# Two half-weighted top-1 expert FFN passes around gated decaying-scan attention

A Trainium2 kernel in raw Bass, and a series of changes to it. Each change is traced through the code, then its result is given.

The kernel normalises 2048 token rows, routes each to one of 8 experts, runs the expert FFN over 23 tiles of 128 slots, adds a gated decaying-scan attention, and then runs a second routed FFN (pass `k` is 0 or 1). Each engine runs its own instruction stream, and counted semaphores, mostly one per pass, order every buffer that passes between them. In `ffn`, Pool gathers token rows into the ring `xg`, the tensor engine runs `turn`, `up` and `down`, the scalar engine applies the ReLU in `hidden`, and the vector engine runs `fetch_x`, `fetch_w1` and `finish`. Ring buffers have `RING` slots, while `hid`, `psT`, `psH` and `psY` alternate between two halves by the parity of the tile. The slot weights come from `slot_weights`, which multiplies `lane_oh` by `tile_w` into `psR`, and Pool scatters the weighted rows into `out` by an accumulating DMA.

## The inputs

The reference program's inputs, by name, type and shape:

~~~text
L0_attn_x: float32 [4, 512, 128]
L0_attn_Wq: float32 [128, 128]
L0_attn_Wv: float32 [128, 128]
L0_attn_Wo: float32 [128, 128]
L0_attn_Wg: float32 [128, 128]
L0_attn_beta: float32 [16]
L0_attn_ln_gamma: float32 [128]
L0_attn_ln_beta: float32 [128]
L0_ffn_w_router: float32 [128, 8]
L0_ffn_w1: float32 [8, 128, 512]
L0_ffn_b1: float32 [8, 512]
L0_ffn_w2: float32 [8, 512, 128]
L0_ffn_b2: float32 [8, 128]
~~~

## The kernel

This version passes the check below.

~~~python
from contextlib import ExitStack
import concourse.bass as bass
from concourse import mybir
ALU = mybir.AluOpType
ACT = mybir.ActivationFunctionType
AX_X = mybir.AxisListType.X
F32 = mybir.dt.float32
F16 = mybir.dt.float16
I32 = mybir.dt.int32
P = 128
H = 128
T = 2048
NT = T // P
SEQ = 512
NG = T // SEQ
TG = SEQ // P
E = 8
F = 512
FC = F // P
NJ = NT + E - 1
RING = 6
W1C = F + FC
EPS = 1e-5
ROUTE_FIRST = False
WARM = [10, 16, 16, 4, 0, 2, 10]
W_SCALE = 4096.0
ROUND = 1.5 * 2.0 ** 23
C_ID, C_TRI, C_ONE, C_CENTER, C_IOTA, C_DEC, C_MASK, C_TOK = 0, 128, 256, 384, 512, 640, 648, 776
C_LANE = C_TOK + NT
C_ROUND = C_LANE + 1
C_SHARE = C_ROUND + 1 + E
C_END = C_SHARE + P
A_Q, A_V, A_G, A_O, A_GAMMA, A_BETA, A_DECAY, A_ROUTER = 0, 128, 256, 384, 512, 513, 514, 515
A_END = A_ROUTER + E
def program(nc, x, w1, w2, b2, attn, const, out):
    with ExitStack() as ctx:
        def sb(name, shape, dt=F32):
            return ctx.enter_context(nc.sbuf_tensor(name, shape, dt))
        def bank(name):
            return ctx.enter_context(nc.psum_tensor(name, [P, 512], F32))
        def sem(name):
            return ctx.enter_context(nc.semaphore(name))
        def sems(name, n):
            return [sem(f"{name}{i}") for i in range(n)]
        xn_dram = nc.dram_tensor("xn_rows", [T + P, H], F32, kind="Internal").ap()
        xn_rows = xn_dram[0:T, :].rearrange("(t p) h -> p t h", p=P)
        x_rows = x.rearrange("(t p) h -> p t h", p=P)
        out_rows = out.rearrange("(t p) h -> p t h", p=P)
        X = sb("X", [P, NT, H])
        XN = sb("XN", [P, NT, H])
        XT = sb("XT", [P, NG, SEQ])
        W1 = sb("W1", [P, E, W1C])
        W2 = sb("W2", [P, E, FC * H])
        B2 = sb("B2", [P, E, H])
        AW = sb("AW", [P, A_END])
        CST = sb("CST", [P, C_END])
        ident = CST[:, C_ID:C_ID + P]
        bns = sb("bns", [P, TG, 6])
        mv = sb("mv", [P, NT, 2])
        vare = sb("vare", [P, NT])
        rstd = sb("rstd", [P, NT])
        neg_half = sb("neg_half", [P, TG])
        nmr = sb("nmr", [P, NT])
        nmean = sb("nmean", [P, NT])
        router = sb("router", [P, E])
        logits = sb("logits", [P, NT, E])
        rmax = sb("rmax", [P, NT])
        z = sb("z", [P, NT, E])
        ez = sb("ez", [P, NT, E])
        ssum = sb("ssum", [P, NT])
        prob = sb("prob", [P, NT])
        half_w = sb("half_w", [P, NT])
        w_rest = sb("w_rest", [P, NT])
        w_parts = sb("w_parts", [P, NT, 3], F16)
        tile_w = sb("tile_w", [P, NT, 3, NJ], F16)
        w_sum = sb("w_sum", [P, NJ])
        w_of_slot = sb("w_of_slot", [P, NJ])
        key = sb("key", [P, NT, E])
        kmax = sb("kmax", [P, NT])
        oh = sb("oh", [P, E, NT])
        cnt = sb("cnt", [P, E])
        run = sb("run", [P, E, NT])
        part = sb("part", [P, 2 * E, NT])
        tiles = sb("tiles", [P, 1 + E])
        ends = sb("ends", [P, 1 + E])
        base = sb("base", [P, E])
        slot = sb("slot", [P, NT])
        slot_i = sb("slot_i", [P, NT], I32)
        lane_i = sb("lane_i", [P, NT], I32)
        tile_i = sb("tile_i", [P, NT], I32)
        idle = sb("idle", [P, 512], F16)
        lane_oh = sb("lane_oh", [P, NT, P], F16)
        tile_oh = sb("tile_oh", [P, NT, NJ], F16)
        tile_tok = sb("tile_tok", [P, NT, NJ], F16)
        unused = sb("unused", [P, NJ])
        row_of_slot = sb("row_of_slot", [P, NJ], I32)
        past = sb("past", [P, NJ, E])
        exp_f = sb("exp_f", [P, NJ])
        expert_of_tile = sb("expert_of_tile", [P, NJ], I32)
        xg = sb("xg", [P, RING, H])
        xgt = sb("xgt", [P, RING, P])
        w1c = sb("w1c", [P, RING, W1C])
        hid = sb("hid", [P, 2, F])
        yb = sb("yb", [P, 2, H])
        ys = sb("ys", [P, RING, H])
        decay_t = sb("decay_t", [P, 1])
        decay = sb("decay", [P, 1])
        decay_row = sb("decay_row", [P, SEQ])
        gb_half = sb("gb_half", [P, 2])
        state = sb("state", [P, 2, SEQ])
        yq = sb("yq", [P, 2, SEQ])
        th = sb("th", [P, 2, SEQ])
        gate2 = sb("gate2", [P, 2, SEQ])
        sq = sb("sq", [P, 2, SEQ])
        dg = sb("dg", [P, 2, SEQ])
        wo_gamma = sb("wo_gamma", [P, H])
        wo_beta = sb("wo_beta", [P, H])
        vary = sb("vary", [P, 2, TG])
        rstd_y = sb("rstd_y", [P, 2, TG])
        psT = [bank("psT0"), bank("psT1")]
        psH = [bank("psH0"), bank("psH1")]
        psY = [bank("psY0"), bank("psY1")]
        psR = bank("psR")
        psX = bank("psX")
        psV, psQ, psG, psD = psH[0], psH[1], psY[0], psY[1]
        def logit_bank(k, g):
            return (psH + psY)[g] if k == 0 else psT[g % 2]
        x_in = sems("x_in", NG)
        w1_in, w2_in, b2_in, aw_in, cst_in = sem("w1_in"), sem("w2_in"), sem("b2_in"), sem("aw_in"), sem("cst_in")
        order = sem("order")
        nh_set, idle_sb = sem("nh_set"), sem("idle_sb")
        var_sb, rstd_sb, xn_sb = sems("var_sb", 3), sems("rstd_sb", 3), sems("xn_sb", 3)
        xt_ps, xt_sb = sems("xt_ps", 3), sems("xt_sb", 3)
        logit_ps, z_sb, ez_sb, cnt_sb = sems("logit_ps", 2), sems("z_sb", 2), sems("ez_sb", 2), sems("cnt_sb", 2)
        pref_ps, hot_sb, row_ps, row_sb = sems("pref_ps", 2), sems("hot_sb", 2), sems("row_ps", 2), sems("row_sb", 2)
        exp_sb, xn_out = sems("exp_sb", 2), sems("xn_out", 2)
        logit_sb = sems("logit_sb", 2)
        pow_sb, spare_out, rw_ps, rw_sb = sem("pow_sb"), sem("spare_out"), sem("rw_ps"), sem("rw_sb")
        xg_in = [sems(f"xg_in{k}_", RING) for k in range(2)]
        y_out = [sems(f"y_out{k}_", RING) for k in range(2)]
        stream_out = sems("stream_out", 2)
        x_back = sems("x_back", NG)
        oht_sb, tok_sb = sems("oht_sb", 2), sems("tok_sb", 2)
        w_hot, w_ps, b_sb = sems("w_hot", 2), sems("w_ps", 2), sems("b_sb", 2)
        xg_ps, xg_sb, w1_sb, h_ps = sems("xg_ps", 2), sems("xg_sb", 2), sems("w1_sb", 2), sems("h_ps", 2)
        h_sb, y_ps, y_sb = sems("h_sb", 2), sems("y_ps", 2), sems("y_sb", 2)
        dt_sb = sem("dt_sb")
        v_ps, q_ps, g_ps, scan_sb, yq_sb = sem("v_ps"), sem("q_ps"), sem("g_ps"), sem("scan_sb"), sem("yq_sb")
        d_ps, th_sb, gate_sb, sq_sb, dg_sb = sem("d_ps"), sem("th_sb"), sem("gate_sb"), sem("sq_sb"), sem("dg_sb")
        beta_ps = sem("beta_ps")
        vy_ps, o_ps, vy_sb, ry_sb, x2_sb = sem("vy_ps"), sem("o_ps"), sem("vy_sb"), sem("ry_sb"), sem("x2_sb")
        def place(q, r):
            return q + r // RING, r % RING
        def ring_total(r):
            return 16 * len(range(r, NJ, RING))
        block = ctx.enter_context(nc.Block())
        @block.sync
        def _(sp):
            for g in range(NG):
                sp.dma_start(X[:, g * TG:(g + 1) * TG, :], x_rows[:, g * TG:(g + 1) * TG, :]).then_inc(x_in[g], 16)
                if g == 0:
                    sp.dma_start(CST[:, :], const).then_inc(cst_in, 16)
                    sp.dma_start(AW[:, :], attn).then_inc(aw_in, 16)
            sp.dma_start(W1[:, :, :].rearrange("p e n -> p (e n)"), w1).then_inc(w1_in, 16)
            sp.wait_ge(cst_in, 16)
            sp.dma_start(xn_dram[T:T + P, :], ident).then_inc(spare_out, 16)
            def store_xn(k, g):
                sp.wait_ge(xn_sb[2 * k], g + 1)
                sp.dma_start(xn_rows[:, g * TG:(g + 1) * TG, :],
                             XN[:, g * TG:(g + 1) * TG, :]).then_inc(xn_out[k], 16)
            def store_stream(k, g):
                sp.dma_start(out_rows[:, g * TG:(g + 1) * TG, :],
                             X[:, g * TG:(g + 1) * TG, :]).then_inc(stream_out[k], 16)
            for g in range(NG):
                store_xn(0, g)
                if g < NG - 1:
                    store_stream(0, g)
            sp.dma_start(W2[:, :, :].rearrange("p e n -> p (e n)"), w2).then_inc(w2_in, 16)
            sp.wait_ge(xg_in[0][1], 16)
            store_stream(0, NG - 1)
            sp.dma_start(B2[:, :, :].rearrange("p e n -> p (e n)"), b2.partition_broadcast(P)).then_inc(b2_in, 16)
            for r in range(RING):
                sp.wait_ge(y_out[0][r], ring_total(r))
            for g in range(NG):
                sp.dma_start(X[:, g * TG:(g + 1) * TG, :], out_rows[:, g * TG:(g + 1) * TG, :]).then_inc(x_back[g], 16)
            for g in range(NG):
                sp.wait_ge(x2_sb, g + 1)
                store_stream(1, g)
                store_xn(1, g)
            for r in range(RING):
                sp.wait_ge(y_out[1][r], ring_total(r))
        @block.gpsimd
        def _(pool):
            nc.gpsimd.memset(neg_half[:, :], -0.5).then_inc(nh_set, 1)
            pool.wait_ge(nh_set, 1)
            def rsqrt_x(n, g):
                c = slice(g * TG, (g + 1) * TG)
                pool.wait_ge(var_sb[n], g + 1)
                nc.gpsimd.tensor_tensor(rstd[:, c], vare[:, c], neg_half[:, :], ALU.pow).then_inc(pow_sb, 1)
                pool.wait_ge(pow_sb, n * NG + g + 1)
                nc.gpsimd.tensor_tensor(nmr[:, c], nmean[:, c], rstd[:, c], ALU.mult).then_inc(rstd_sb[n], 1)
            def rsqrt_y(b):
                pool.wait_ge(vy_sb, b + 1)
                nc.gpsimd.tensor_tensor(rstd_y[:, b % 2, :], vary[:, b % 2, :], neg_half[:, :],
                                        ALU.pow).then_inc(ry_sb, 1)
            def tile_tokens(k):
                pool.wait_ge(oht_sb[k], 1)
                nc.gpsimd.tensor_tensor(tile_tok[:, :, :], tile_oh[:, :, :],
                                        CST[:, C_TOK:C_TOK + NT].unsqueeze(2).broadcast_to([P, NT, NJ]),
                                        ALU.mult).then_inc(tok_sb[k], 1)
                for a in range(3):
                    last = nc.gpsimd.tensor_tensor(tile_w[:, :, a, :], tile_oh[:, :, :],
                                                   w_parts[:, :, a].unsqueeze(2).broadcast_to([P, NT, NJ]), ALU.mult)
                last.then_inc(w_hot[k], 1)
            def ffn(k):
                tile_tokens(k)
                pool.wait_ge(row_sb[k], 1)
                pool.wait_ge(xn_out[k], 16 * NG)
                def gather(j):
                    if j >= RING:
                        pool.wait_ge(xg_ps[k], j - RING + 1)
                    pool.indirect_dma_start(out=xg[:, j % RING, :], out_offset=None, in_=xn_dram,
                                            in_offset=bass.IndirectOffsetOnAxis(ap=row_of_slot[:, j:j + 1], axis=0)
                                            ).then_inc(xg_in[k][j % RING], 16)
                for j in range(RING):
                    gather(j)
                for j in range(NJ):
                    pool.wait_ge(y_sb[k], j + 1)
                    if j == 0:
                        pool.wait_ge(stream_out[k], 16 * NG)
                    pool.indirect_dma_start(out=out, in_=ys[:, j % RING, :], in_offset=None,
                                            out_offset=bass.IndirectOffsetOnAxis(ap=row_of_slot[:, j:j + 1], axis=0),
                                            bounds_check=T - 1, oob_is_err=False, compute_op=ALU.add
                                            ).then_inc(y_out[k][j % RING], 16)
                    if j + RING < NJ:
                        gather(j + RING)
            for g in range(NG):
                rsqrt_x(0, g)
            pool.wait_ge(spare_out, 16)
            ffn(0)
            for g in range(NG):
                rsqrt_x(1, g)
            for b in range(NG):
                rsqrt_y(b)
                rsqrt_x(2, b)
            ffn(1)
        @block.scalar
        def _(act):
            def evacuate(n, g):
                act.wait_ge(xt_ps[n], g + 1)
                nc.scalar.copy(XT[:, g, :], psT[g % 2][:, :]).then_inc(xt_sb[n], 1)
            def softmax_exp(k):
                act.wait_ge(z_sb[k], 1)
                nc.scalar.activation(ez[:, :, :], z[:, :, :], ACT.Exp).then_inc(ez_sb[k], 1)
            def normalise(n, g):
                act.wait_ge(rstd_sb[n], g + 1)
                for t in range(g * TG, (g + 1) * TG):
                    last = nc.scalar.activation(XN[:, t, :], X[:, t, :], ACT.Identity, scale=rstd[:, t:t + 1],
                                                bias=nmr[:, t:t + 1])
                last.then_inc(xn_sb[n], 1)
            def hidden(k, j, r):
                u = r % 2
                act.wait_ge(h_ps[k], j + 1)
                act.wait_ge(w1_sb[k], j + 1)
                for c in range(FC):
                    nc.scalar.activation(hid[:, u, c * P:(c + 1) * P], psH[u][:, c * P:(c + 1) * P], ACT.Relu,
                                         bias=w1c[:, r, F + c:F + c + 1]).then_inc(h_sb[k], 1)
            def ffn(k):
                with act.Fori(0, NJ // RING) as q:
                    for r in range(RING):
                        hidden(k, q * RING + r, r)
                for j in range(NJ - NJ % RING, NJ):
                    hidden(k, j, j % RING)
            def tanh_gate(b):
                act.wait_ge(g_ps, b + 1)
                nc.scalar.activation(th[:, b % 2, :], psG[:, :], ACT.Tanh, scale=0.5).then_inc(th_sb, 1)
            def square(b):
                act.wait_ge(d_ps, b + 1)
                nc.scalar.activation(sq[:, b % 2, :], psD[:, :], ACT.Square).then_inc(sq_sb, 1)
            act.wait_ge(aw_in, 16)
            nc.scalar.activation(decay_t[:, :], AW[:, A_DECAY:A_DECAY + 1], ACT.Tanh, scale=0.5).then_inc(dt_sb, 1)
            evacuate(0, 0)
            evacuate(0, 1)
            normalise(0, 0)
            evacuate(0, 2)
            evacuate(0, 3)
            for g in range(1, NG):
                normalise(0, g)
            softmax_exp(0)
            ffn(0)
            normalise(1, 0)
            evacuate(1, 0)
            normalise(1, 1)
            evacuate(1, 1)
            tanh_gate(0)
            square(0)
            normalise(1, 2)
            tanh_gate(1)
            evacuate(1, 2)
            normalise(1, 3)
            for b in range(NG):
                if b + 1 < NG:
                    square(b + 1)
                if b + 2 < NG:
                    tanh_gate(b + 2)
                evacuate(2, b)
                if b + 3 < NG:
                    evacuate(1, b + 3)
                normalise(2, b)
            softmax_exp(1)
            ffn(1)
        @block.tensor
        def _(pe):
            def keep_warm(n, bank_):
                for _ in range(n):
                    nc.tensor.matmul(bank_[:, :], idle[:, 0:P], idle[:, :], start=True, stop=True)
            def transpose_x(n, g, bank_read=None):
                pe.wait_ge(*((x_in[g], 16), (xn_sb[1], g + 1), (x2_sb, g + 1))[n])
                source = XN if n == 1 else X
                if bank_read:
                    pe.wait_ge(*bank_read)
                for i in range(TG):
                    last = nc.tensor.transpose(psT[g % 2][:, i * P:(i + 1) * P], source[:, g * TG + i, :], ident)
                last.then_inc(xt_ps[n], 1)
            def route(k, g):
                pe.wait_ge(xt_sb[2 * k], g + 1)
                for i in range(TG):
                    last = nc.tensor.matmul(logit_bank(k, g)[:, i * E:(i + 1) * E], XT[:, g, i * P:(i + 1) * P],
                                            router[:, :], start=True, stop=True)
                last.then_inc(logit_ps[k], 1)
            def slot_table(k):
                keep_warm(WARM[5], psR)
                pe.wait_ge(cnt_sb[k], 1)
                nc.tensor.matmul(psX[:, 0:E], CST[:, C_TRI:C_TRI + P], cnt[:, :], start=True, stop=True)
                nc.tensor.matmul(psX[:, E:2 * E], CST[:, C_SHARE:C_SHARE + P], cnt[:, :],
                                 start=True, stop=True).then_inc(pref_ps[k], 1)
                keep_warm(WARM[6], psR)
                pe.wait_ge(hot_sb[k], 1)
                pe.wait_ge(tok_sb[k], 1)
                for t in range(NT):
                    last = nc.tensor.matmul(psX[:, 2 * E:2 * E + NJ], lane_oh[:, t, :], tile_tok[:, t, :],
                                            start=(t == 0), stop=(t == NT - 1))
                last.then_inc(row_ps[k], 1)
            def slot_weights(k):
                pe.wait_ge(w_hot[k], 1)
                for t in range(NT):
                    last = nc.tensor.matmul(psR[:, 0:3 * NJ], lane_oh[:, t, :],
                                            tile_w[:, t, :, :].rearrange("p a j -> p (a j)"),
                                            start=(t == 0), stop=(t == NT - 1))
                last.then_inc(w_ps[k], 1)
            def turn(k, q, r):
                q, r = place(q, r)
                pe.wait_ge(xg_in[k][r], q * 16 + 16)
                nc.tensor.transpose(psT[r % 2][:, 0:P], xg[:, r, :], ident).then_inc(xg_ps[k], 1)
            def up(k, q, r):
                q, r = place(q, r)
                j, u = q * RING + r, r % 2
                pe.wait_ge(w1_sb[k], j + 1)
                pe.wait_ge(xg_sb[k], j + 1)
                for c in range(FC):
                    last = nc.tensor.matmul(psH[u][:, c * P:(c + 1) * P], w1c[:, r, c * P:(c + 1) * P],
                                            xgt[:, r, :], start=True, stop=True)
                last.then_inc(h_ps[k], 1)
            def down(k, q, r):
                j, u = q * RING + r, r % 2
                if not isinstance(j, int) or j >= 2:
                    pe.wait_ge(b_sb[k], j - 1)
                e = pe.value_load(expert_of_tile[0:1, bass.ds(j, 1)], min_val=0, max_val=E - 1)
                for c in range(FC):
                    pe.wait_ge(h_sb[k], j * FC + (c + 1))
                    last = nc.tensor.matmul(psY[u][:, 0:H], hid[:, u, c * P:(c + 1) * P],
                                            W2[:, bass.ds(e, 1), c * H:(c + 1) * H].rearrange("p e n -> p (e n)"),
                                            start=(c == 0), stop=(c == FC - 1))
                last.then_inc(y_ps[k], 1)
            def ffn(k):
                slot_weights(k)
                keep_warm(WARM[1], psH[0])
                pe.wait_ge(exp_sb[k], 1)
                turn(k, 0, 0)
                turn(k, 0, 1)
                up(k, 0, 0)
                def steady(q, r):
                    turn(k, q, r + 2)
                    up(k, q, r + 1)
                    if k == 0 and isinstance(q, int) and q + r == 0:
                        pe.wait_ge(w2_in, 16)
                    down(k, q, r)
                rounds = (NJ - 2) // RING
                for r in range(RING):
                    steady(0, r)
                with pe.Fori(1, rounds) as q:
                    for r in range(RING):
                        steady(q, r)
                for r in range(NJ - 2 - rounds * RING):
                    steady(rounds, r)
                q, r = divmod(NJ - 2, RING)
                up(k, q, r + 1)
                down(k, q, r)
                down(k, *place(q, r + 1))
            def project(b):
                pe.wait_ge(xt_sb[1], b + 1)
                for bank_, col, sem_, free in ((psV, A_V, v_ps, scan_sb), (psQ, A_Q, q_ps, yq_sb),
                                               (psG, A_G, g_ps, gate_sb)):
                    if b:
                        pe.wait_ge(free, b)
                    nc.tensor.matmul(bank_[:, :], AW[:, col:col + H], XT[:, b, :],
                                     start=True, stop=True).then_inc(sem_, 1)
            def centre(b):
                pe.wait_ge(yq_sb, b + 1)
                if b:
                    pe.wait_ge(dg_sb, b)
                nc.tensor.matmul(psD[:, :], CST[:, C_CENTER:C_CENTER + P], yq[:, b % 2, :],
                                 start=True, stop=True).then_inc(d_ps, 1)
            def token_variance(b):
                pe.wait_ge(sq_sb, b + 1)
                pe.wait_ge(xt_sb[1], min(b + 3, NG))
                if b >= 2:
                    pe.wait_ge(logit_sb[1], b - 1)
                for i in range(TG):
                    last = nc.tensor.matmul(psT[b % 2][:, i:i + 1], sq[:, b % 2, i * P:(i + 1) * P],
                                            CST[:, C_ONE:C_ONE + 1], start=True, stop=True)
                last.then_inc(vy_ps, 1)
            def out_beta(b):
                pe.wait_ge(gate_sb, b + 1)
                if b:
                    pe.wait_ge(x2_sb, b)
                for i in range(TG):
                    last = nc.tensor.matmul(psX[:, i * P:(i + 1) * P], gate2[:, b % 2, i * P:(i + 1) * P],
                                            wo_beta[:, :], start=True, stop=True)
                last.then_inc(beta_ps, 1)
            def out_gamma(b):
                pe.wait_ge(dg_sb, b + 1)
                for i in range(TG):
                    last = nc.tensor.matmul(psR[:, i * P:(i + 1) * P], dg[:, b % 2, i * P:(i + 1) * P],
                                            wo_gamma[:, :], start=True, stop=True)
                last.then_inc(o_ps, 1)
            pe.wait_ge(idle_sb, 1)
            keep_warm(WARM[0], psR)
            pe.wait_ge(cst_in, 16)
            pe.wait_ge(aw_in, 16)
            nc.tensor.matmul(psX[:, 0:E], CST[:, C_CENTER:C_CENTER + P], AW[:, A_ROUTER:A_ROUTER + E],
                             start=True, stop=True).then_inc(rw_ps, 1)
            transpose_x(0, 0)
            transpose_x(0, 1)
            pe.wait_ge(rw_sb, 1)
            for g in range(NG):
                route(0, g)
                if g + 2 < NG:
                    transpose_x(0, g + 2, (xt_sb[0], g + 1))
            slot_table(0)
            ffn(0)
            pe.wait_ge(x_back[0], 16)
            keep_warm(WARM[2], psR)
            transpose_x(1, 0)
            keep_warm(WARM[3], psR)
            project(0)
            transpose_x(1, 1)
            centre(0)
            project(1)
            out_beta(0)
            transpose_x(1, 2, (xt_sb[1], 1))
            token_variance(0)
            out_gamma(0)
            for b in range(NG):
                if b + 1 < NG:
                    centre(b + 1)
                if b + 2 < NG:
                    project(b + 2)
                transpose_x(2, b, (vy_sb, b + 1))
                if b + 3 < NG:
                    transpose_x(1, b + 3, (xt_sb[1], b + 2))
                if b + 1 < NG:
                    out_beta(b + 1)
                if ROUTE_FIRST or b + 1 == NG:
                    route(1, b)
                if b + 1 < NG:
                    token_variance(b + 1)
                    out_gamma(b + 1)
                    if not ROUTE_FIRST:
                        route(1, b)
            slot_table(1)
            ffn(1)
        @block.vector
        def _(dve):
            steps = [0]
            def mark(ins):
                steps[0] += 1
                ins.then_inc(order, 1)
                return steps[0]
            def step(ins):
                dve.wait_ge(order, mark(ins))
            def over(ap, n):
                return ap.unsqueeze(2).broadcast_to([ap.shape[0], ap.shape[1], n])
            def rows(ap, n):
                return ap.unsqueeze(1).broadcast_to([ap.shape[0], n, ap.shape[1]])
            v = nc.vector
            def ln_stats(n, g):
                for i in range(TG):
                    last = v.bn_stats(bns[:, i, :], X[:, g * TG + i, :])
                step(last)
                for i in range(TG):
                    last = v.bn_aggr(mv[:, g * TG + i, :], bns[:, i, :])
                step(last)
                v.tensor_scalar(nmean[:, g * TG:(g + 1) * TG], mv[:, g * TG:(g + 1) * TG, 0], -1.0, None, ALU.mult)
                v.tensor_scalar(vare[:, g * TG:(g + 1) * TG], mv[:, g * TG:(g + 1) * TG, 1], EPS, None,
                                ALU.add).then_inc(var_sb[n], 1)
            def keep_logits(k, g):
                dve.wait_ge(logit_ps[k], g + 1)
                dve.wait_ge(rstd_sb[2 * k], g + 1)
                c = slice(g * TG, (g + 1) * TG)
                v.tensor_tensor(logits[:, c, :], logit_bank(k, g)[:, 0:TG * E].rearrange("p (t e) -> p t e", e=E),
                                over(rstd[:, c], E), ALU.mult).then_inc(logit_sb[k], 1)
            def routing(k):
                dve.wait_ge(logit_sb[k], NG)
                step(v.tensor_reduce(rmax[:, :], logits[:, :, :], AX_X, ALU.max))
                v.tensor_tensor(z[:, :, :], logits[:, :, :], over(rmax[:, :], E), ALU.subtract).then_inc(z_sb[k], 1)
                dve.wait_ge(z_sb[k], 1)
                step(v.scalar_tensor_tensor(key[:, :, :], z[:, :, :], 0.0, rows(CST[:, C_DEC:C_DEC + E], NT),
                                            ALU.is_equal, ALU.mult))
                step(v.tensor_reduce(kmax[:, :], key[:, :, :], AX_X, ALU.max))
                step(v.tensor_tensor(oh[:, :, :].rearrange("p e t -> p t e"), key[:, :, :], over(kmax[:, :], E),
                                     ALU.is_equal))
                v.tensor_reduce(cnt[:, :], oh[:, :, :], AX_X, ALU.add).then_inc(cnt_sb[k], 1)
                counted = mark(v.tensor_tensor_scan(run[:, :, :].rearrange("p e t -> p (e t)"),
                                                    CST[:, C_MASK:C_MASK + NT * E],
                                                    oh[:, :, :].rearrange("p e t -> p (e t)"), 0.0, ALU.mult, ALU.add))
                dve.wait_ge(ez_sb[k], 1)
                summed = mark(v.tensor_reduce(ssum[:, :], ez[:, :, :], AX_X, ALU.add))
                dve.wait_ge(order, counted)
                v.tensor_tensor(part[:, 0:E, :], run[:, :, :], oh[:, :, :], ALU.mult)
                dve.wait_ge(order, summed)
                inverted = mark(v.reciprocal(prob[:, :], ssum[:, :]))
                dve.wait_ge(pref_ps[k], 1)
                rounded = mark(v.tensor_scalar(tiles[:, 1:1 + E], psX[:, E:2 * E], 0.5 - 0.5 / P, ROUND, ALU.add, ALU.add))
                dve.wait_ge(order, inverted)
                weighted = mark(v.tensor_scalar(half_w[:, :], prob[:, :], 0.5 * W_SCALE, None, ALU.mult))
                dve.wait_ge(order, rounded)
                added = mark(v.tensor_tensor_scan(ends[:, :], CST[:, C_ROUND:C_ROUND + 1 + E], tiles[:, :], 0.0,
                                                  ALU.add, ALU.add))
                dve.wait_ge(order, weighted)
                first = mark(v.tensor_copy(w_parts[:, :, 0], half_w[:, :]))
                dve.wait_ge(order, added)
                based = mark(v.scalar_tensor_tensor(base[:, :], ends[:, 0:E], float(P), psX[:, 0:E], ALU.mult, ALU.add))
                dve.wait_ge(order, first)
                rest = mark(v.tensor_tensor(w_rest[:, :], half_w[:, :], w_parts[:, :, 0], ALU.subtract))
                dve.wait_ge(order, based)
                placed = mark(v.tensor_tensor(part[:, E:2 * E, :], oh[:, :, :], over(base[:, :], NT), ALU.mult))
                dve.wait_ge(order, rest)
                second = mark(v.tensor_copy(w_parts[:, :, 1], w_rest[:, :]))
                dve.wait_ge(order, placed)
                slotted = mark(v.tensor_reduce(slot[:, :], part[:, :, :].rearrange("p e t -> p t e"), AX_X, ALU.add))
                dve.wait_ge(order, second)
                v.tensor_tensor(w_parts[:, :, 2], w_rest[:, :], w_parts[:, :, 1], ALU.subtract)
                dve.wait_ge(order, slotted)
                step(v.tensor_scalar(slot_i[:, :], slot[:, :], -1.0, None, ALU.add))
                v.tensor_scalar(tile_i[:, :], slot_i[:, :], 7, None, ALU.logical_shift_right)
                step(v.tensor_scalar(lane_i[:, :], slot_i[:, :], P - 1, None, ALU.bitwise_and))
                v.tensor_tensor(tile_oh[:, :, :], rows(CST[:, C_IOTA:C_IOTA + NJ], NT), over(tile_i[:, :], NJ),
                                ALU.is_equal).then_inc(oht_sb[k], 1)
                v.tensor_tensor(lane_oh[:, :, :], rows(CST[:, C_IOTA:C_IOTA + P], NT), over(lane_i[:, :], P),
                                ALU.is_equal).then_inc(hot_sb[k], 1)
                step(v.tensor_tensor(past[:, :, :], rows(ends[:, 1:1 + E], NJ), over(CST[:, C_IOTA:C_IOTA + NJ], E),
                                     ALU.is_le))
                step(v.tensor_reduce(exp_f[:, :], past[:, :, :], AX_X, ALU.add))
                v.tensor_scalar(expert_of_tile[:, :], exp_f[:, :], float(E - 1), None, ALU.min).then_inc(exp_sb[k], 1)
                dve.wait_ge(row_ps[k], 1)
                step(v.tensor_scalar(unused[:, :], psX[:, 2 * E:2 * E + NJ], 0.0, CST[:, C_LANE:C_LANE + 1],
                                     ALU.is_equal, ALU.mult))
                v.scalar_tensor_tensor(row_of_slot[:, :], psX[:, 2 * E:2 * E + NJ], float(T), unused[:, :],
                                       ALU.add, ALU.add).then_inc(row_sb[k], 1)
            def expert(j):
                return dve.value_load(expert_of_tile[0:1, bass.ds(j, 1)], min_val=0, max_val=E - 1)
            def fetch_w1(k, q, r):
                q, r = place(q, r)
                e = expert(q * RING + r)
                v.tensor_copy(w1c[:, r, :], W1[:, bass.ds(e, 1), :].rearrange("p e n -> p (e n)")
                              ).then_inc(w1_sb[k], 1)
            def fetch_x(k, q, r):
                q, r = place(q, r)
                dve.wait_ge(xg_ps[k], q * RING + (r + 1))
                v.tensor_copy(xgt[:, r, :], psT[r % 2][:, 0:P]).then_inc(xg_sb[k], 1)
            def finish(k, q, r):
                e = expert(q * RING + r)
                if not isinstance(q, int) or q:
                    dve.wait_ge(y_out[k][r], q * 16)
                elif k + r == 0:
                    dve.wait_ge(b2_in, 16)
                dve.wait_ge(y_ps[k], q * RING + (r + 1))
                v.tensor_tensor(yb[:, r % 2, :], psY[r % 2][:, 0:H],
                                B2[:, bass.ds(e, 1), :].rearrange("p e n -> p (e n)"), ALU.add).then_inc(b_sb[k], 1)
                dve.wait_ge(b_sb[k], q * RING + (r + 1))
                weight = w_of_slot[:, bass.ds(q * RING + r, 1)]
                v.tensor_tensor(ys[:, r, :], yb[:, r % 2, :], weight.broadcast_to([P, H]), ALU.mult).then_inc(y_sb[k], 1)
            def ffn(k):
                dve.wait_ge(exp_sb[k], 1)
                for r in range(3):
                    fetch_w1(k, 0, r)
                dve.wait_ge(w_ps[k], 1)
                step(v.tensor_reduce(w_sum[:, :], psR[:, 0:3 * NJ].rearrange("p (a j) -> p j a", a=3), AX_X, ALU.add))
                step(v.tensor_scalar(w_of_slot[:, :], w_sum[:, :], 1.0 / W_SCALE, None, ALU.mult))
                fetch_x(k, 0, 0)
                fetch_x(k, 0, 1)
                def steady(q, r):
                    fetch_x(k, q, r + 2)
                    s = q * RING + r
                    if not isinstance(s, int) or s > RING - 3:
                        dve.wait_ge(h_ps[k], s - (RING - 4))
                        dve.wait_ge(h_sb[k], FC * s - FC * (RING - 4))
                    fetch_w1(k, q, r + 3)
                    finish(k, q, r)
                rounds = (NJ - 3) // RING
                for r in range(RING):
                    steady(0, r)
                with dve.Fori(1, rounds) as q:
                    for r in range(RING):
                        steady(q, r)
                for r in range(NJ - 3 - rounds * RING):
                    steady(rounds, r)
                for s in range(NJ - 3, NJ):
                    if s + 2 < NJ:
                        fetch_x(k, *divmod(s + 2, RING))
                    finish(k, *divmod(s, RING))
            def stream_stats(b):
                dve.wait_ge(x_back[b], 16)
                ln_stats(1, b)
            def attend(b):
                u = b % 2
                dve.wait_ge(v_ps, b + 1)
                v.tensor_tensor_scan(state[:, u, :], decay_row[:, :], psV[:, :], 0.0,
                                     ALU.mult, ALU.add).then_inc(scan_sb, 1)
                dve.wait_ge(scan_sb, b + 1)
                dve.wait_ge(q_ps, b + 1)
                v.tensor_tensor(yq[:, u, :], psQ[:, :], state[:, u, :], ALU.mult).then_inc(yq_sb, 1)
                dve.wait_ge(th_sb, b + 1)
                v.scalar_tensor_tensor(gate2[:, u, :], th[:, u, :], 1.0, psG[:, :], ALU.add,
                                       ALU.mult).then_inc(gate_sb, 1)
            def gate(b):
                u = b % 2
                dve.wait_ge(gate_sb, b + 1)
                dve.wait_ge(d_ps, b + 1)
                dve.wait_ge(sq_sb, b + 1)
                v.tensor_tensor(dg[:, u, :], psD[:, :], gate2[:, u, :], ALU.mult).then_inc(dg_sb, 1)
            def var_y(b):
                dve.wait_ge(vy_ps, b + 1)
                v.tensor_scalar(vary[:, b % 2, :], psT[b % 2][:, 0:TG], 1.0 / H, EPS, ALU.mult,
                                ALU.add).then_inc(vy_sb, 1)
            def add_attention(b):
                dve.wait_ge(o_ps, b + 1)
                dve.wait_ge(beta_ps, b + 1)
                dve.wait_ge(ry_sb, b + 1)
                for i in range(TG):
                    t = b * TG + i
                    last = v.scalar_tensor_tensor(X[:, t, :], psR[:, i * P:(i + 1) * P], rstd_y[:, b % 2, i:i + 1],
                                                  X[:, t, :], ALU.mult, ALU.add)
                step(last)
                chunk = X[:, b * TG:(b + 1) * TG, :].rearrange("p t h -> p (t h)")
                v.tensor_tensor(chunk, chunk, psX[:, :], ALU.add).then_inc(x2_sb, 1)
                dve.wait_ge(x2_sb, b + 1)
                ln_stats(2, b)
            v.memset(idle[:, :], 0.0).then_inc(idle_sb, 1)
            v.memset(tiles[:, 0:1], ROUND)
            for g in range(NG):
                dve.wait_ge(x_in[g], 16)
                ln_stats(0, g)
                if g == 0:
                    dve.wait_ge(rw_ps, 1)
                    v.tensor_copy(router[:, :], psX[:, 0:E]).then_inc(rw_sb, 1)
            dve.wait_ge(cst_in, 16)
            for g in range(NG):
                keep_logits(0, g)
            routing(0)
            dve.wait_ge(w1_in, 16)
            ffn(0)
            dve.wait_ge(dt_sb, 1)
            v.tensor_scalar(decay[:, :], decay_t[:, :], 0.5, 0.5, ALU.mult, ALU.add)
            v.memset(decay_row[:, :], 1.0)
            step(v.tensor_scalar(gb_half[:, :], AW[:, A_GAMMA:A_GAMMA + 2], 0.5, None, ALU.mult))
            v.tensor_scalar(decay_row[:, :], decay_row[:, :], decay[:, 0:1], None, ALU.mult)
            v.tensor_scalar(wo_gamma[:, :], AW[:, A_O:A_O + H], gb_half[:, 0:1], None, ALU.mult)
            step(v.tensor_scalar(wo_beta[:, :], AW[:, A_O:A_O + H], gb_half[:, 1:2], None, ALU.mult))
            for g in range(NG):
                stream_stats(g)
            attend(0)
            gate(0)
            for b in range(NG):
                var_y(b)
                if b + 1 < NG:
                    attend(b + 1)
                add_attention(b)
                if b:
                    keep_logits(1, b - 1)
                if b + 1 < NG:
                    gate(b + 1)
            keep_logits(1, NG - 1)
            routing(1)
            ffn(1)
def kernel(**inputs):
    import numpy as np
    import concourse.bacc as bacc
    from concourse.bass_utils import run_bass_kernel_spmd
    a = {n: np.asarray(v) for n, v in inputs.items()}
    w1 = a["L0_ffn_w1"].transpose(1, 0, 2)
    b1 = a["L0_ffn_b1"].reshape(E, FC, P).transpose(2, 0, 1)
    w2 = a["L0_ffn_w2"].reshape(E, FC, P, H).transpose(2, 0, 1, 3)
    attn = np.concatenate([a["L0_attn_Wq"].T, a["L0_attn_Wv"].T, a["L0_attn_Wg"].T, a["L0_attn_Wo"].T,
                           a["L0_attn_ln_gamma"][:, None], a["L0_attn_ln_beta"][:, None],
                           np.repeat(a["L0_attn_beta"], H // a["L0_attn_beta"].shape[0])[:, None],
                           a["L0_ffn_w_router"]], axis=1)
    const = np.zeros((P, C_END), np.float32)
    const[:, C_ID:C_ID + P] = np.eye(P)
    const[:, C_TRI:C_TRI + P] = np.triu(np.ones((P, P)), 1)
    const[:, C_ONE:C_ONE + P] = 1.0
    const[:, C_CENTER:C_CENTER + P] = np.eye(P) - 1.0 / H
    const[:, C_IOTA:C_IOTA + P] = np.arange(P)
    const[:, C_DEC:C_DEC + E] = E - np.arange(E)
    const[:, C_MASK:C_MASK + NT * E] = np.tile(np.arange(NT) > 0, E)
    const[:, C_TOK:C_TOK + NT] = np.arange(P)[:, None] + P * np.arange(NT) - T
    const[:, C_LANE] = np.arange(P)
    const[:, C_ROUND:C_ROUND + 1 + E] = -ROUND
    const[:, C_SHARE:C_SHARE + P] = 1.0 / P
    arrays = {
        "x": np.ascontiguousarray(a["L0_attn_x"].reshape(T, H)),
        "w1": np.ascontiguousarray(np.concatenate([w1, b1], axis=2).reshape(P, E * W1C)),
        "w2": np.ascontiguousarray(w2.reshape(P, E * F)),
        "b2": np.ascontiguousarray(a["L0_ffn_b2"].reshape(E * H)),
        "attn": np.ascontiguousarray(attn),
        "const": const,
    }
    nc = bacc.Bacc("TRN2", target_bir_lowering=False, num_devices=1)
    args = [nc.dram_tensor(n, v.shape, mybir.dt.from_np(v.dtype), kind="ExternalInput").ap()
            for n, v in arrays.items()]
    out = nc.dram_tensor("out", (T, H), F32, kind="ExternalOutput").ap()
    program(nc, *args, out)
    r = run_bass_kernel_spmd(nc, [arrays], core_ids=[0])
    return r.results[0]["out"].reshape(a["L0_attn_x"].shape)
~~~

## The check

Each version is built for the chip and then run in the instruction-level simulator with its race detector on. The run must end, and the outputs must be finite and agree with the reference within bounds. A version can fail by a data race (a PSUM bank conflict among them), a semaphore race, a deadlock, NaN or inf, wrong values, a read of memory that it has not written, or a refusal by the build. The simulator fills memory that was never written with NaN and refuses most reads of bytes that still belong to an earlier tile.

## Change 1, to the kernel above

~~~diff
--- before.py
+++ after.py
@@ -18,7 +18,7 @@
 F = 512
 FC = F // P
 NJ = NT + E - 1
-RING = 6
+RING = 8
 W1C = F + FC
 EPS = 1e-5
 ROUTE_FIRST = False
@@ -266,7 +266,7 @@
                     nc.scalar.activation(hid[:, u, c * P:(c + 1) * P], psH[u][:, c * P:(c + 1) * P], ACT.Relu,
                                          bias=w1c[:, r, F + c:F + c + 1]).then_inc(h_sb[k], 1)
             def ffn(k):
-                with act.Fori(0, NJ // RING) as q:
+                for q in range(NJ // RING):
                     for r in range(RING):
                         hidden(k, q * RING + r, r)
                 for j in range(NJ - NJ % RING, NJ):
@@ -363,7 +363,7 @@
                 last.then_inc(h_ps[k], 1)
             def down(k, q, r):
                 j, u = q * RING + r, r % 2
-                if not isinstance(j, int) or j >= 2:
+                if r >= 2 or j >= 2:
                     pe.wait_ge(b_sb[k], j - 1)
                 e = pe.value_load(expert_of_tile[0:1, bass.ds(j, 1)], min_val=0, max_val=E - 1)
                 for c in range(FC):
@@ -385,14 +385,14 @@
                     if k == 0 and isinstance(q, int) and q + r == 0:
                         pe.wait_ge(w2_in, 16)
                     down(k, q, r)
-                rounds = (NJ - 2) // RING
-                for r in range(RING):
-                    steady(0, r)
-                with pe.Fori(1, rounds) as q:
-                    for r in range(RING):
+                steady(0, 0)
+                steady(0, 1)
+                rounds = (NJ - 4) // RING
+                with pe.Fori(0, rounds) as q:
+                    for r in range(2, 2 + RING):
                         steady(q, r)
-                for r in range(NJ - 2 - rounds * RING):
-                    steady(rounds, r)
+                for j in range(2 + rounds * RING, NJ - 2):
+                    steady(*divmod(j, RING))
                 q, r = divmod(NJ - 2, RING)
                 up(k, q, r + 1)
                 down(k, q, r)
@@ -581,7 +581,7 @@
                 v.tensor_copy(xgt[:, r, :], psT[r % 2][:, 0:P]).then_inc(xg_sb[k], 1)
             def finish(k, q, r):
                 e = expert(q * RING + r)
-                if not isinstance(q, int) or q:
+                if q:
                     dve.wait_ge(y_out[k][r], q * 16)
                 elif k + r == 0:
                     dve.wait_ge(b2_in, 16)
@@ -602,20 +602,10 @@
                 fetch_x(k, 0, 1)
                 def steady(q, r):
                     fetch_x(k, q, r + 2)
-                    s = q * RING + r
-                    if not isinstance(s, int) or s > RING - 3:
-                        dve.wait_ge(h_ps[k], s - (RING - 4))
-                        dve.wait_ge(h_sb[k], FC * s - FC * (RING - 4))
                     fetch_w1(k, q, r + 3)
                     finish(k, q, r)
-                rounds = (NJ - 3) // RING
-                for r in range(RING):
-                    steady(0, r)
-                with dve.Fori(1, rounds) as q:
-                    for r in range(RING):
-                        steady(q, r)
-                for r in range(NJ - 3 - rounds * RING):
-                    steady(rounds, r)
+                for j in range(NJ - 3):
+                    steady(*divmod(j, RING))
                 for s in range(NJ - 3, NJ):
                     if s + 2 < NJ:
                         fetch_x(k, *divmod(s + 2, RING))
~~~

The change raises `RING` to 8, unrolls the ring loops on the scalar and vector engines, re-bases the tensor engine's loop at tile 2, and drops the `h_ps` and `h_sb` waits before `fetch_w1`. Two things are to be checked: whether every reader of a `w1c` slot is done before `fetch_w1` overwrites it, and whether the re-based `steady` calls cover each tile once with matching slots and counts.

With `RING = 8`, the vector engine's `steady` for tile j lets `fetch_w1` put tile j+3 into the `w1c` slot of tile j-5. That slot's readers are `up` and `hidden` of tile j-5. Earlier in the same stream, `finish` of tile j-1 waited for `y_ps[k]` to reach j, so `down` of tile j-1 is done. Matmuls complete in program order (the Trainium skill, "TensorE: Matmul & The Clock Gate"), so `up` of j-5 is done. That `down` had also waited for `h_sb[k]` to reach 4j, which counts every activation of tiles 0 to j-1. Both readers have finished.

On the tensor engine, `steady(0, 0)` and `steady(0, 1)` take tiles 0 and 1. `rounds` is 19 // 8 = 2, so the loop takes 2 to 9 and 10 to 17, and `range(18, 21)` takes the rest. `turn` and `up` thus reach 0 to 22 once each, and `down` adds 21 and 22 at the end. `place` folds `r + 2`, at most 11, into the next `q`. `down` uses only `j` and the parity of `r`, and waits for `b_sb[k]` from tile 2 on. The vector engine covers 20 + 3 tiles and the scalar engine 16 + 7.

Verdict: it passes the check.

Result: the version passed the check.

## Change 2, to the kernel above

~~~diff
--- before.py
+++ after.py
@@ -595,11 +595,15 @@
                 dve.wait_ge(exp_sb[k], 1)
                 for r in range(3):
                     fetch_w1(k, 0, r)
+                dve.wait_ge(oht_sb[k], 1)
+                for a in range(3):
+                    last = v.tensor_tensor(tile_w[:, :, a, :], tile_oh[:, :, :], over(w_parts[:, :, a], NJ), ALU.mult)
+                last.then_inc(w_hot[k], 1)
+                fetch_x(k, 0, 0)
+                fetch_x(k, 0, 1)
                 dve.wait_ge(w_ps[k], 1)
                 step(v.tensor_reduce(w_sum[:, :], psR[:, 0:3 * NJ].rearrange("p (a j) -> p j a", a=3), AX_X, ALU.add))
                 step(v.tensor_scalar(w_of_slot[:, :], w_sum[:, :], 1.0 / W_SCALE, None, ALU.mult))
-                fetch_x(k, 0, 0)
-                fetch_x(k, 0, 1)
                 def steady(q, r):
                     fetch_x(k, q, r + 2)
                     s = q * RING + r
@@ -639,7 +643,8 @@
                 dve.wait_ge(gate_sb, b + 1)
                 dve.wait_ge(d_ps, b + 1)
                 dve.wait_ge(sq_sb, b + 1)
-                v.tensor_tensor(dg[:, u, :], psD[:, :], gate2[:, u, :], ALU.mult).then_inc(dg_sb, 1)
+                v.scalar_tensor_tensor(dg[:, u, :], psD[:, :], gb_half[:, 0:1], gate2[:, u, :], ALU.mult,
+                                       ALU.mult).then_inc(dg_sb, 1)
             def var_y(b):
                 dve.wait_ge(vy_ps, b + 1)
                 v.tensor_scalar(vary[:, b % 2, :], psT[b % 2][:, 0:TG], 1.0 / H, EPS, ALU.mult,
~~~

The change has the vector engine write `tile_w` and increment `w_hot` in `ffn`, moves two `fetch_x` calls ahead of the `w_ps` wait, and multiplies `gb_half` into `dg` in `gate`. Two things are to be checked: whether `tile_w` and `w_hot` have one ordered producer before `slot_weights` reads, and whether the factor `gb_half[:, 0:1]` enters the product of `dg` and `wo_gamma` exactly once.

`tile_tokens` still runs on Pool: once `oht_sb[k]` is 1 it writes the three parts of `tile_w` and adds 1 to `w_hot[k]`. The vector `ffn` now writes the same three parts and adds 1 as well. `slot_weights` passes at `pe.wait_ge(w_hot[k], 1)`, so Pool's increment alone lets its matmuls read. The vector engine must first finish `routing` and three `fetch_w1` copies. Its last wait on the tensor engine is `row_ps[k]`, which counts matmuls ahead of `slot_weights`, and its `w_ps[k]` wait stands behind the writes. Nothing orders the vector write after those reads: a data race. The two writers are unordered too, but the reads are the latest accesses the vector write meets. Both engines form equal products, so a chip would find equal bytes here; the detector's rule is broken.

`wo_gamma` already holds `A_O` times `gb_half[:, 0:1]`, and `dg` now carries that factor too. `out_gamma` sums its square, 0.25·gamma² for 0.5·gamma. That wrong value arises after `ffn(0)` and shows only when outputs are compared, so the race is met first.

Verdict: it fails with a data race.

Result: the version failed with a data race.

~~~text
RaceCondition: Single-core race (core 0)
WRITE(tile_w) without proper synchronization with prior op READ(tile_w) which is PE instruction #74, but this WRITE is only synchronized with PE instructions through #73.
Prior Instruction I-916 :  PE Matmult wait:S[w_hot0]>=1 out=[dt.float32@psR_set:[[512, 128], [1, 69]]] in=[dt.float16@tile_w_set:[[1104, 128], [1, 69]], dt.float16@lane_oh_set:[[2048, 128], [1, 128]]] start_tensor_calc=True stop_tensor_calc=False tile_size=(128, 128) tile_position=(0, 0) 
Current Instruction I-3301 : DVE TensorTensor wait:S[oht_sb0]>=1 out=[dt.float16@tile_w_set:[[1104, 128], [69, 16], [1, 23]]] in=[dt.float16@tile_oh_set:[[368, 128], [1, 368]], dt.float16@w_parts_set:[[48, 128], [3, 16], [0, 23]]] op=AluOpType.mult 
~~~

## Change 3, on top of change 1

~~~diff
--- before.py
+++ after.py
@@ -595,17 +595,31 @@
                 dve.wait_ge(exp_sb[k], 1)
                 for r in range(3):
                     fetch_w1(k, 0, r)
+                dve.wait_ge(oht_sb[k], 1)
+                for a in range(3):
+                    last = v.tensor_tensor(tile_w[:, :, a, :], tile_oh[:, :, :], over(w_parts[:, :, a], NJ), ALU.mult)
+                last.then_inc(w_hot[k], 1)
+                fetch_x(k, 0, 0)
+                fetch_x(k, 0, 1)
                 dve.wait_ge(w_ps[k], 1)
                 step(v.tensor_reduce(w_sum[:, :], psR[:, 0:3 * NJ].rearrange("p (a j) -> p j a", a=3), AX_X, ALU.add))
                 step(v.tensor_scalar(w_of_slot[:, :], w_sum[:, :], 1.0 / W_SCALE, None, ALU.mult))
-                fetch_x(k, 0, 0)
-                fetch_x(k, 0, 1)
                 def steady(q, r):
                     fetch_x(k, q, r + 2)
+                    s = q * RING + r
+                    if not isinstance(s, int) or s > RING - 3:
+                        dve.wait_ge(h_ps[k], s - (RING - 4))
+                        dve.wait_ge(h_sb[k], FC * s - FC * (RING - 4))
                     fetch_w1(k, q, r + 3)
                     finish(k, q, r)
-                for j in range(NJ - 3):
-                    steady(*divmod(j, RING))
+                rounds = (NJ - 3) // RING
+                for r in range(RING):
+                    steady(0, r)
+                with dve.Fori(1, rounds) as q:
+                    for r in range(RING):
+                        steady(q, r)
+                for r in range(NJ - 3 - rounds * RING):
+                    steady(rounds, r)
                 for s in range(NJ - 3, NJ):
                     if s + 2 < NJ:
                         fetch_x(k, *divmod(s + 2, RING))
@@ -629,7 +643,8 @@
                 dve.wait_ge(gate_sb, b + 1)
                 dve.wait_ge(d_ps, b + 1)
                 dve.wait_ge(sq_sb, b + 1)
-                v.tensor_tensor(dg[:, u, :], psD[:, :], gate2[:, u, :], ALU.mult).then_inc(dg_sb, 1)
+                v.scalar_tensor_tensor(dg[:, u, :], psD[:, :], gb_half[:, 0:1], gate2[:, u, :], ALU.mult,
+                                       ALU.mult).then_inc(dg_sb, 1)
             def var_y(b):
                 dve.wait_ge(vy_ps, b + 1)
                 v.tensor_scalar(vary[:, b % 2, :], psT[b % 2][:, 0:TG], 1.0 / H, EPS, ALU.mult,
~~~

The change restores the vector engine's hardware loop and its `h_ps` and `h_sb` waits, writes `tile_w` in the vector `ffn`, and multiplies `gb_half` into `dg`. Two things are to be checked: whether the gamma factor reaches the output of `out_gamma` exactly once through `dg` and `wo_gamma`, and whether all writes of `tile_w` are ordered against each other and before `slot_weights` passes `w_hot`.

`gb_half` is 0.5 times the gamma and beta columns, and `wo_gamma` is `AW[:, A_O:A_O + H]` times `gb_half[:, 0:1]`. `gate` now also multiplies `psD` by `gb_half[:, 0:1]` on the way into `dg`. `out_gamma` contracts `dg` with `wo_gamma` over the same partitions, so each term carries 0.25·gamma² where 0.5·gamma belongs. That is a wrong value, but it arises in the attention, after `ffn(0)`, and shows only when outputs are compared.

`tile_w` has two writers in each pass. Pool's `tile_tokens` writes it after `oht_sb[k]` and adds 1 to `w_hot[k]`; the new vector lines wait for the same `oht_sb[k]` and add another 1. `slot_weights` needs only 1, so after Pool's increment its matmuls read `tile_w`. The vector writes come after `routing`, whose `row_ps[k]` wait covers only the matmuls ahead of `slot_weights`, and before the `w_ps[k]` wait. A vector write therefore meets the `slot_weights` read unordered, in pass 0, and nothing orders it against Pool's writes either. The products are equal, so a chip would keep the same bytes in `tile_w`, but the race detector refuses the access.

Verdict: it fails with a data race.

Result: the version failed with a data race.

~~~text
RaceCondition: Single-core race (core 0)
WRITE(tile_w) without proper synchronization with prior op READ(tile_w) which is PE instruction #74, but this WRITE is only synchronized with PE instructions through #73.
Prior Instruction I-1018 :  PE Matmult wait:S[w_hot0]>=1 out=[dt.float32@psR_set:[[512, 128], [1, 69]]] in=[dt.float16@tile_w_set:[[1104, 128], [1, 69]], dt.float16@lane_oh_set:[[2048, 128], [1, 128]]] start_tensor_calc=True stop_tensor_calc=False tile_size=(128, 128) tile_position=(0, 0) 
Current Instruction I-3267 : DVE TensorTensor wait:S[oht_sb0]>=1 out=[dt.float16@tile_w_set:[[1104, 128], [69, 16], [1, 23]]] in=[dt.float16@tile_oh_set:[[368, 128], [1, 368]], dt.float16@w_parts_set:[[48, 128], [3, 16], [0, 23]]] op=AluOpType.mult 
~~~
